# A change to a kernel

A Trainium2 kernel in raw Bass. Each change is traced through the code before it is run; then its result is given, and at the end why.

## The inputs

From the reference program:

~~~python
kernel_name = 'mk_vit_tower_d2_tok_img1024_r4_bfb637'
~~~

The reference program's inputs, by name, type and shape:

~~~text
x: float32 [16, 96, 96, 3]
L0_tok_W_proj: float32 [256, 768]
L0_tok_b_proj: float32 [256]
L0_tok_pos_emb: float32 [36, 256]
L0_attn_W_kqv: float32 [768, 256]
L0_ffn_Wp1: float32 [256, 128]
L0_ffn_bp1: float32 [128]
L0_ffn_Wp2: float32 [128, 8]
L0_ffn_bp2: float32 [8]
L0_ffn_W1: float32 [8, 256, 512]
L0_ffn_b1: float32 [8, 512]
L0_ffn_W2: float32 [8, 512, 256]
L0_ffn_b2: float32 [8, 256]
L0_ffn_Wo: float32 [256, 256]
L0_ffn_bo: float32 [256]
L1_attn_qkv_w: float32 [256, 768]
L1_attn_qkv_b: float32 [768]
L1_attn_out_w: float32 [256, 256]
L1_attn_out_b: float32 [256]
L1_attn_w1: float32 [256, 1024]
L1_attn_b1: float32 [1024]
L1_attn_w2: float32 [1024, 256]
L1_attn_b2: float32 [256]
L1_attn_g1: float32 [256]
L1_attn_be1: float32 [256]
L1_attn_g2: float32 [256]
L1_attn_be2: float32 [256]
L1_ffn_gate_w: float32 [8, 256]
L1_ffn_experts_gate_up: float32 [8, 704, 256]
L1_ffn_experts_down: float32 [8, 256, 352]
L1_ffn_shared_gate_w: float32 [704, 256]
L1_ffn_shared_up_w: float32 [704, 256]
L1_ffn_shared_down_w: float32 [256, 704]
L1_ffn_shared_expert_gate_w: float32 [1, 256]
~~~

## The kernel

This version passes the check below. Parts that the changes do not touch are left out, as marked.

~~~python
from contextlib import ExitStack
import numpy as np
import concourse.bass as bass
from concourse import mybir
F32 = mybir.dt.float32
F32R = mybir.dt.float32r
U32 = mybir.dt.uint32
ALU = mybir.AluOpType
ACT = mybir.ActivationFunctionType
AX = mybir.AxisListType
IMGS, SEQ, EMB, PATCH = 16, 36, 256, 768
TOK = IMGS * SEQ
CH = EMB // 128
HALVES = 2
HT = TOK // HALVES
PAIRS = IMGS // 2
HPAIRS = PAIRS // HALVES
HEADS, HD = 16, 16
CHH = 128 // HD
SLOT = 64
PAD = SLOT - SEQ
KP = PATCH // 128
EXP, FFN = 8, 512
FC = FFN // 128
NAV = 128
DFF = 1024
DC = DFF // 128
# ... lines 28 to 34 stand in the diff
RC = HT // RT
ROUTE = EXP + 1
EPS = 1e-5
DEN_EPS = 1e-6
NEG = -1e30
COLS = {}
_at = 0
for _name, _n in (("b_proj", CH), ("pos", CH * SEQ), ("bp1", 1), ("bp2", EXP), ("bo", CH), ("bq", CH),
                  ("out_b", CH), ("b1", DC), ("b2", CH), ("g1", CH), ("be1", CH), ("g2", CH), ("be2", CH)):
# ... lines 44 to 53 left out
def tower(nc, patches, w_proj, w_kqv, cols, consts, wp1, wp2, w1x, b1x, w2x, b2x, wo,
          qkv_w, kv_b, out_w, ffn_w1, ffn_w2, route_w, moe_gu, moe_down, out):
    with ExitStack() as ctx:
        def sb(name, shape, dt=F32, where=ctx):
            return where.enter_context(nc.sbuf_tensor(name, shape, dt))
        def sem(name):
            return ctx.enter_context(nc.semaphore(name))
        gate_dram = nc.dram_tensor("gate_dram", (ROUTE, TOK), F32, kind="Internal").ap()
        ps = ctx.enter_context(nc.psum_tensor("ps", [128, 8, 512], F32))
# ... lines 63 to 66 left out
        xn = sb("xn", [128, CH, TOK + PAD])
        xs = sb("xs", [128, CH, TOK])
# ... lines 69 to 79 left out
        route_sb = sb("route_sb", [128, CH, ROUTE])
# ... lines 81 to 95 left out
        def col(name, a=0, n=1):
            return vec[:, COLS[name][0] + a:COLS[name][0] + a + n]
        def const(name):
            return cst[:, CONST[name][0]:CONST[name][1]]
        ident = const("ident")
# ... lines 101 to 103 left out
        with ExitStack() as reg:
            fw1 = sb("fw1", [128, CH, DFF], where=reg)
            fw2 = sb("fw2", [128, DC, EMB], where=reg)
            hid = sb("hid", [128, DC, HT], where=reg)
# ... lines 108 to 110 left out
        with ExitStack() as reg:
            hhi = sb("hhi", [128, 2, MC, TOK], F32R, where=reg)
            hlo = sb("hlo", [128, 2, MC, TOK], F32R, where=reg)
        holdC = sb("holdC", [128, 9216])
        with ExitStack() as reg:
            X = sb("X", [128, KP, TOK], where=reg)
# ... lines 117 to 128 left out
        with ExitStack() as reg:
            gate = sb("gate", [128, ROUTE, TOK], where=reg)
            xhi = sb("xhi", [128, CH, TOK], F32R, where=reg)
            xlo = sb("xlo", [128, CH, TOK], F32R, where=reg)
# ... lines 133 to 136 left out
        with ExitStack() as reg:
            guhi = sb("guhi", [128, 2, GU], F32R, where=reg)
            gulo = sb("gulo", [128, 2, GU], F32R, where=reg)
            dnhi = sb("dnhi", [128, 2, DOWN], F32R, where=reg)
            dnlo = sb("dnlo", [128, 2, DOWN], F32R, where=reg)
            guraw = sb("guraw", [128, 2, GU], where=reg)
            dnraw = sb("dnraw", [128, 2, DOWN], where=reg)
            sil = sb("sil", [128, 2, 2, HT], where=reg)
            prod = sb("prod", [128, 2, HT], where=reg)
            wrows = sb("wrows", [ROUTE, TOK], where=reg)
            rlog = sb("rlog", [ROUTE, TOK], where=reg)
# ... lines 148 to 157 left out
        S = {}
        for name in (
            "patch_in", "cols_in", "const_in", "kqv_in", "wp_in", "qkv_in", "wout_in", "wo_in", "kvb_in",
            "wp1_in", "wp2_in", "b1_in", "b2_in", "route_in", "w1a_in", "w2a_in", "fw_in",
            "setup", "act_setup", "pool_setup", "dve_step", "act_step", "pool_step",
            "tok_mm", "h_ready", "mean_mm", "centred", "squared", "var_mm", "rstd_ready", "normed",
            "qk_mm", "q_ready", "kx_dve", "kx_act", "v_mm", "v_ready",
            "score_mm", "biased", "row_max", "shifted", "exped", "prob_ready", "prob_mm", "pT_ready", "pv_mm", "attn_added",
            "p1_mm", "p1_act", "p2_mm", "p2_logit", "p2_exp", "pick_ready", "hot_mm", "hot_ready",
            "w1_copied", "w2_copied", "f1_mm", "f1_gelu", "f1_t", "f1_T_ready", "f2_mm", "f2_ready", "f2_t", "r_ready",
# ... lines 168 to 180 stand in the diff
        rmx = sb("rmx", [RT, HALVES, RC, 8])
        rix = sb("rix", [RT, HALVES, RC, 8], U32)
        rixf = sb("rixf", [RT, HALVES, RC, 8])
        rsum = sb("rsum", [RT, HALVES, RC])
        rm2 = sb("rm2", [RT, HALVES, RC, EXP])
        def half(t):
            return slice(t * HT, (t + 1) * HT)
# ... lines 188 to 193 left out
        def _(sp):
            sp.dma_start(cst[:, :], consts).then_inc(S["const_in"], 16)
            sp.dma_start(vec[:, :], cols).then_inc(S["cols_in"], 16)
            sp.dma_start(wp[:, :, :], w_proj).then_inc(S["wp_in"], 16)
            sp.dma_start(X[:, :, :], patches).then_inc(S["patch_in"], 16)
            sp.dma_start(kqv[:, :, :], w_kqv).then_inc(S["kqv_in"], 16)
            sp.dma_start(w1a[:, :, :, :], w1x).then_inc(S["w1a_in"], 16)
            sp.dma_start(w2a[:, :, :, :], w2x).then_inc(S["w2a_in"], 16)
            sp.dma_start(wo_sb[:, :, :], wo).then_inc(S["wo_in"], 16)
            sp.wait_ge(S["score_mm"], PAIRS)
            sp.dma_start(qkv[:, :, :], qkv_w).then_inc(S["qkv_in"], 16)
            sp.dma_start(kvb[:, :], kv_b.partition_broadcast(128)).then_inc(S["kvb_in"], 16)
            sp.dma_start(wout[:, :, :], out_w).then_inc(S["wout_in"], 16)
            sp.dma_start(fw1[:, :, :], ffn_w1).then_inc(S["fw_in"], 16)
            sp.dma_start(fw2[:, :, :], ffn_w2).then_inc(S["fw_in"], 16)
            sp.wait_ge(S["w1_copied"], IMGS)
            sp.wait_ge(S["w2_copied"], IMGS)
            for e in range(BLOCKS):
                if e >= 2:
                    sp.wait_ge(S["w_hi"], 3 * (e - 1))
                    sp.wait_ge(S["w_lo"], 3 * (e - 1))
                sp.dma_start(guraw[:, e % 2, :], moe_gu[e]).then_inc(raw_in[e % 2], 16)
# ... lines 216 to 222 stand in the diff
        def _(pool):
            pool.dma_start(wp1_sb[:, :, :], wp1).then_inc(S["wp1_in"], 16)
            pool.dma_start(wp2_sb[:, :], wp2).then_inc(S["wp2_in"], 16)
            pool.dma_start(b1_sb[:, :], b1x).then_inc(S["b1_in"], 16)
            pool.dma_start(b2_sb[:, :], b2x).then_inc(S["b2_in"], 16)
            pool.dma_start(route_sb[:, :, :], route_w).then_inc(S["route_in"], 16)
            pool.memset(eps[:, :], EPS).then_inc(S["pool_setup"], 1)
            pool.memset(xn[:, :, TOK:], 0.0).then_inc(S["pool_setup"], 1)
# ... lines 231 to 234 left out
            for p in range(PAIRS):
                pool.wait_ge(S["row_max"], p + 1)
                s = sc[:, p % 2, :].rearrange("p (h k) -> p h k", k=SEQ)
                pool.tensor_tensor(s, s, top[:, p % 2, :].unsqueeze(2).to_broadcast([128, HEADS, SEQ]),
                                   ALU.subtract).then_inc(S["shifted"], 1)
            pool.wait_ge(S["f1_mm"], PAIRS)
            pool.wait_ge(S["f2_mm"], PAIRS)
            pool.memset(vx[:, :, :, 128:], 1.0).then_inc(S["pool_setup"], 1)
            pool.memset(xp[:, :, :], 0.0).then_inc(S["pool_setup"], 1)
            pool.wait_ge(S["w_rows"], HALVES)
# ... lines 245 to 262 stand in the diff
            steps = [0]
            def link(ins):
                steps[0] += 1
                ins.then_inc(S["act_step"], 1)
                act.wait_ge(S["act_step"], steps[0])
            def square(k, t):
                n = HALVES * k + t
                act.wait_ge(S["centred"], n + 1)
                act.activation(sq[:, :, half(t)], xc[:, :, half(t)], ACT.Square).then_inc(S["squared"], 1)
            def inverse_root(k, t):
                n = HALVES * k + t
                act.wait_ge(S["var_mm"], n + 1)
                link(act.activation(rstd[:, half(t)], ps[:, 4 * t + 1, 0:HT], ACT.Ln, bias=eps[:, :]))
                act.activation(rstd[:, half(t)], rstd[:, half(t)], ACT.Exp, scale=-0.5).then_inc(S["rstd_ready"], 1)
            def norm(k):
                for t in range(HALVES):
                    square(k, t)
                for t in range(HALVES):
                    inverse_root(k, t)
# ... lines 282 to 285 left out
            for t in range(HALVES):
                act.wait_ge(S["qk_mm"], 2 * t + 1)
                act.activation(q[:, :, half(t)], ps[:, 4 * t + 2:4 * t + 4, 0:HT], ACT.Copy,
                               scale=float(EMB) ** -0.5).then_inc(S["q_ready"], 1)
                act.wait_ge(S["qk_mm"], 2 * t + 2)
                for g in range(CHH):
                    last = act.activation(kx[:, t, 1, g, :], ps[:, 4 * t + 1, 0:HT], ACT.Copy,
                                          scale=const("head")[:, g:g + 1])
                last.then_inc(S["kx_act"], 1)
            act.wait_ge(S["pool_setup"], 5)
            for t in range(HALVES):
                act.wait_ge(S["v_mm"], t + 1)
                for b in range(2):
                    for o in range(2):
                        i0 = 8 * t + 4 * b
                        src = ps[64 * o:64 * o + 64, 4 * t + 2 + b, :].rearrange("p (i d) -> p i d", d=HD)
# ... lines 302 to 305 left out
            def turned_probs(p):
# ... lines 307 to 309 left out
                src = ps[:, 4:6, :].rearrange("p b (j i s) -> p (b j) i s", j=4, i=2)
# ... lines 311 to 313 left out
            for p in range(PAIRS + 2):
                if p >= 2:
                    turned_probs(p - 2)
                if p < PAIRS:
                    act.wait_ge(S["shifted"], p + 1)
                    act.activation(sc[:, p % 2, :], sc[:, p % 2, :], ACT.Exp).then_inc(S["exped"], 1)
            norm(1)
            for t in range(HALVES):
                act.wait_ge(S["p1_mm"], t + 1)
                act.activation(act8[:, t, :], ps[:, 4 * t, 0:8], ACT.Gelu, bias=col("bp1")).then_inc(S["p1_act"], 1)
# ... lines 324 to 327 left out
            def second_matrix(p):
                act.wait_ge(S["pick_ready"], p // HPAIRS + 1)
                if p >= 2:
                    act.wait_ge(S["f2_mm"], p - 1)
# ... lines 332 to 337 left out
            for p in range(PAIRS + 3):
                if p < PAIRS:
                    act.wait_ge(S["f1_mm"], p + 1)
                    if p >= 2:
                        act.wait_ge(S["f1_t"], p - 1)
                    act.activation(hg[:, p % 2, :], ps[:, p % 2, :], ACT.Gelu).then_inc(S["f1_gelu"], 1)
                if p >= 3:
                    act.wait_ge(S["f2_mm"], p - 2)
# ... lines 346 to 354 left out
            for t in range(HALVES):
# ... lines 356 to 359 left out
                act.activation(xs[:, :, half(t)], xs[:, :, half(t)], ACT.Exp).then_inc(S["lq_exp"], 1)
            for p in range(PAIRS + 3):
                if p < PAIRS:
                    act.wait_ge(S["k_min"], p + 1)
                    act.activation(ke[:, p % 2, 0:EMB], ke[:, p % 2, 0:EMB], ACT.Exp).then_inc(S["k_exp"], 1)
                if p >= 3:
                    act.wait_ge(S["y_t"], p - 2)
                    src = ps[:, 6 + (p - 3) % 2, 0:2 * 128].rearrange("p (c i s) -> p c i s", c=CH, i=2)
                    dst = yT[:, :, 2 * (p - 3) * SEQ:2 * (p - 2) * SEQ].rearrange("p c (i s) -> p c i s", i=2)
                    for c in range(CH):
# ... lines 370 to 425 stand in the diff
            def link(ins):
                steps[0] += 1
                ins.then_inc(S["dve_step"], 1)
                dve.wait_ge(S["dve_step"], steps[0])
            def centre(k, t, src):
                n = HALVES * k + t
                dve.wait_ge(S["mean_mm"], n + 1)
                mean = ps[:, 4 * t, 0:HT].unsqueeze(1).to_broadcast([128, CH, HT])
                dve.tensor_tensor(xc[:, :, half(t)], src[:, :, half(t)], mean, ALU.subtract).then_inc(S["centred"], 1)
            def scale(k, t, out_ap, gain=None):
                n = HALVES * k + t
                dve.wait_ge(S["rstd_ready"], n + 1)
                by = rstd[:, half(t)].unsqueeze(1).to_broadcast([128, CH, HT])
                dve.wait_ge(S["centred"], n + 1)
                if gain is None:
                    dve.tensor_tensor(out_ap[:, :, half(t)], xc[:, :, half(t)], by, ALU.mult)\
                       .then_inc(S["normed"], 1)
                else:
                    g, b = gain
                    link(dve.tensor_tensor(out_ap[:, :, half(t)], xc[:, :, half(t)], by, ALU.mult))
                    for c in range(CH):
# ... lines 447 to 452 stand in the diff
            for t in range(HALVES):
                dve.wait_ge(S["tok_mm"], t + 1)
                for c in range(CH):
                    pos = col("pos", c * SEQ, SEQ).unsqueeze(1).to_broadcast([128, HT // SEQ, SEQ])
                    dve.scalar_tensor_tensor(
                        out=h[:, c, half(t)].rearrange("p (i s) -> p i s", s=SEQ),
                        in0=ps[:, 4 * t + 2 + c, 0:HT].rearrange("p (i s) -> p i s", s=SEQ),
                        scalar=col("b_proj", c), in1=pos, op0=ALU.add, op1=ALU.add).then_inc(S["h_ready"], 1)
# ... lines 461 to 510 left out
            for t in range(HALVES):
# ... lines 512 to 514 left out
                dve.tensor_scalar(nmx[:, t:t + 1], mx8[:, t, 0:1], -1.0, None, ALU.mult).then_inc(S["p2_logit"], 1)
            for t in range(HALVES):
# ... lines 517 to 520 left out
                dve.max_index(pick[:, t, :], mx8[:, t, :], pr8[:, t, :]).then_inc(S["pick_ready"], 1)
                dve.wait_ge(S["pick_ready"], t + 1)
                link(dve.tensor_copy(pickf[:, t:t + 1], pick[:, t, 0:1]))
                dve.tensor_scalar(hot[:, t, :], const("iota")[0:8], pickf[:, t:t + 1], None, ALU.is_equal)\
# ... lines 525 to 531 left out
            for p in range(PAIRS + 4):
                if p < PAIRS:
                    dve.wait_ge(S["pick_ready"], p // HPAIRS + 1)
                    for i in range(2):
                        if i == 0 and p == 0:
                            dve.wait_ge(S["pv_mm"], PAIRS)
                        if i == 0 and p >= 2:
                            dve.wait_ge(S["f1_mm"], p - 1)
# ... lines 540 to 543 left out
                if 1 <= p <= PAIRS:
                    dve.wait_ge(S["f1_t"], p)
                    if p >= 3:
                        dve.wait_ge(S["f2_mm"], p - 2)
# ... lines 548 to 550 left out
                if p >= 4:
                    dve.wait_ge(S["f2_t"], p - 3)
                    src = ps[:, 6 + p % 2, 0:2 * 128].rearrange("p (c i s) -> p c i s", c=CH, i=2)
# ... lines 554 to 574 left out
            for t in range(HALVES):
                dve.wait_ge(S["normed"], 2 * HALVES + t + 1)
                centre(3, t, rT)
            for t in range(HALVES):
                scale(3, t, xn, ("g1", "be1"))
                dve.wait_ge(S["normed"], 3 * HALVES + t + 1)
# ... lines 581 to 599 left out
            def keys(p):
# ... lines 601 to 606 left out
                dve.tensor_tensor(kf[:, p % 2, 0:EMB], kv[:, 0:EMB], kvb[:, 0:EMB], ALU.add).then_inc(S["k_ready"], 1)
                dve.tensor_tensor(vx[:, p % 2, :, 0:128], kv[:, EMB:].rearrange("p (c n) -> p c n", c=CH),
                                  kvb[:, EMB:].rearrange("p (c n) -> p c n", c=CH), ALU.add).then_inc(S["v2_ready"], 1)
                dve.wait_ge(S["k_ready"], p + 1)
                dve.tensor_scalar(ke[:, p % 2, 0:EMB], kf[:, p % 2, 0:EMB], 0.0, None, ALU.min).then_inc(S["k_min"], 1)
            def keys_b(p):
                dve.wait_ge(S["k_exp"], p + 1)
                dve.scalar_tensor_tensor(out=kf[:, p % 2, 0:EMB], in0=kf[:, p % 2, 0:EMB], scalar=0.0,
                                         in1=ke[:, p % 2, 0:EMB], op0=ALU.max, op1=ALU.add).then_inc(S["kf_ready"], 1)
# ... lines 616 to 645 left out
            for t in range(HALVES):
                dve.wait_ge(S["out_mm"], t + 1)
                dve.tensor_tensor(xs[:, :, half(t)], xs[:, :, half(t)], ps[:, 4 * t + 2:4 * t + 4, 0:HT], ALU.add)\
                   .then_inc(S["x_ready"], 1)
            for t in range(HALVES):
                dve.wait_ge(S["x_ready"], t + 1)
                centre(4, t, xs)
            for t in range(HALVES):
                scale(4, t, xn, ("g2", "be2"))
            for t in range(HALVES):
# ... lines 656 to 706 stand in the diff
                for n, (lo, hi, raw) in enumerate((
                        (gulo[:, e % 2, :], guhi[:, e % 2, :], guraw[:, e % 2, :]),
                        (dnlo[:, e % 2, 0:2 * EMB], dnhi[:, e % 2, 0:2 * EMB], dnraw[:, e % 2, 0:2 * EMB]),
                        (dnlo[0:96, e % 2, 2 * EMB:], dnhi[0:96, e % 2, 2 * EMB:], dnraw[0:96, e % 2, 2 * EMB:]))):
# ... lines 711 to 745 stand in the diff
                for k in range(ks):
                    last = pe.matmul(ps[:, bank, 0:HT], w[:, k, 128 * m:128 * m + 128], x[:, k, half(t)],
                                     start=(k == 0), stop=(k == ks - 1))
                return last
            def mean(k, t, src):
                for c in range(CH):
                    last = pe.matmul(ps[:, 4 * t, 0:HT], ones_mean, src[:, c, half(t)], start=(c == 0),
                                     stop=(c == CH - 1))
                last.then_inc(S["mean_mm"], 1)
            def variance(k, t):
                pe.wait_ge(S["squared"], HALVES * k + t + 1)
                for c in range(CH):
                    last = pe.matmul(ps[:, 4 * t + 1, 0:HT], ones_mean, sq[:, c, half(t)], start=(c == 0),
                                     stop=(c == CH - 1))
                last.then_inc(S["var_mm"], 1)
# ... lines 761 to 773 left out
            for t in range(HALVES):
                pe.wait_ge(S["normed"], t + 1)
# ... lines 776 to 782 left out
            pe.wait_ge(S["normed"], HALVES)
# ... lines 784 to 839 left out
            for t in range(HALVES):
                pe.wait_ge(S["normed"], HALVES + t + 1)
# ... lines 842 to 850 left out
            for t in range(HALVES):
                pe.wait_ge(S["hot_ready"], t + 1)
                pe.transpose(ps[0:EXP, 4 * t, 16:24], hot[:, t, :], ident[0:8, 0:8]).then_inc(S["hot_mm"], 1)
# ... lines 854 to 856 left out
            def rows_up(p):
# ... lines 858 to 866 left out
                last.then_inc(S["f1_mm"], 1)
# ... lines 868 to 874 left out
            def rows_down(p):
# ... lines 876 to 886 left out
                last.then_inc(S["f2_mm"], 1)
# ... lines 888 to 904 left out
            pe.wait_ge(S["r_ready"], PAIRS)
# ... lines 906 to 914 left out
            for t in range(HALVES):
                pe.wait_ge(S["normed"], 2 * HALVES + t + 1)
# ... lines 917 to 920 left out
            for t in range(HALVES):
                pe.wait_ge(S["normed"], 3 * HALVES + t + 1)
# ... lines 923 to 977 left out
            pe.wait_ge(S["yT_ready"], PAIRS)
# ... lines 979 to 981 left out
                last.then_inc(S["out_mm"], 1)
            for t in range(HALVES):
                pe.wait_ge(S["x_ready"], t + 1)
                mean(4, t, xs)
# ... lines 986 to 1062 stand in the diff
    return np.ascontiguousarray(w.reshape(k // 128, 128, m).transpose(1, 0, 2))
def kernel(**inp):
    import concourse.bacc as bacc
    from concourse.bass_utils import run_bass_kernel_spmd
    a = {k: np.asarray(v) for k, v in inp.items()}
    side = 96 // 16
    x = a["x"].reshape(IMGS, side, 16, side, 16, 3).transpose(2, 4, 5, 0, 1, 3).reshape(PATCH, TOK)
    kqv = a["L0_attn_W_kqv"].T
# ... lines 1071 to 1092 left out
    alibi = np.where(rel[:, None, :] > 0, np.float32(NEG), slopes[None, :, None] * rel[:, None, :])
    both = np.zeros((128, HEADS * SEQ), np.float32)
    both[0:SEQ] = both[64:64 + SEQ] = alibi.reshape(SEQ, -1)
    fix("alibi", both)
    part = np.arange(128)[:, None] // HD
    fix("head", part == np.arange(CHH)[None])
    fix("block", np.concatenate([part == np.arange(128)[None] // HD, part == np.arange(CHH)[None]], 1))
    fix("iota", np.arange(EXP)[None])
    w1 = a["L0_ffn_W1"].reshape(EXP, CH, 128, FFN).transpose(2, 0, 1, 3)
# ... lines 1102 to 1111 stand in the diff
            down[e, :rows, m] = d[r0:r0 + rows]
    route = np.concatenate([a["L1_ffn_gate_w"], a["L1_ffn_shared_expert_gate_w"]], 0).T
    arrays = {
        "patches": wt(x), "w_proj": wt(a["L0_tok_W_proj"].T), "w_kqv": wt(np.concatenate([kqv[:, :2 * EMB], v], 1)),
        "cols": cols, "consts": consts, "wp1": wt(a["L0_ffn_Wp1"]), "wp2": a["L0_ffn_Wp2"],
# ... lines 1117 to 1119 left out
        "moe_gu": gu, "moe_down": down.reshape(BLOCKS, 128, DOWN),
# ... lines 1121 to 1129 left out
~~~

## The check

Each version is built for the chip and then run in the instruction-level simulator with its race detector on. The run must end, and the outputs must be finite and agree with the reference within bounds. A version can fail by a data race, a semaphore race, a deadlock, NaN or inf, wrong values, a read of memory that it has not written, or a refusal by the build. The simulator fills memory that was never written with NaN and refuses most reads of bytes that still belong to an earlier tile.

## Change 1, to the kernel above

~~~diff
--- before.py
+++ after.py
@@ -28,7 +28,9 @@
 MOE_I = 352
 MCH = [(0, 128), (128, 128), (256, 96)]
 MC = len(MCH)
-BLOCKS = EXP + 2
+SHARED = 2
+BLOCKS = SHARED + EXP
+STEPS = 2 * MC
 GU = CH * 2 * MOE_I
 DOWN = MC * EMB
 RT = 96
@@ -168,13 +170,14 @@
             "wo_mm", "ffn_added",
             "lq_mm", "slotted", "lq_min", "lq_relu", "lq_exp", "lq_ready", "kv_mm", "k_ready", "k_min", "k_exp", "kf_ready", "v2_ready", "state_mm", "state_ready",
             "y_mm", "y_ready", "y_t", "yT_ready", "out_mm", "x_ready",
-            "up_mm", "up_gelu", "ff_mm", "ff_added",
-            "x_hi", "x_lo", "r_mm", "r_copied", "r_t", "r_max", "r_exp", "r_w", "r_back", "w_rows", "gate_in", "gate_out",
-            "g_mm", "u_mm", "silu", "gated", "h_mul", "h_hi", "h_lo", "down_mm", "raw_used", "w_hi", "w_lo",
+            "up_mm", "up_gelu", "ff_k_mm", "ff_mm", "ff_added",
+            "x_hi", "x_lo", "r_mm", "r_copied", "r_t", "r_max", "r_exp", "r_w", "r_back", "w_rows", "gate_out", "shared_added",
+            "g_mm", "u_mm", "silu", "gated", "h_mul", "h_hi", "h_lo", "down_mm", "last_down", "w_hi", "w_lo",
             "moe_added", "stored",
         ):
             S[name] = sem(name)
         raw_in = [sem(f"raw_in{i}") for i in range(2)]
+        gate_in = [sem(f"gate_in{e}") for e in range(ROUTE)]
         rtok = sb("rtok", [RT, HALVES, RC, ROUTE])
         rex = sb("rex", [RT, HALVES, RC, ROUTE])
         rw = sb("rw", [RT, HALVES, RC, ROUTE])
@@ -216,7 +219,7 @@
                 sp.dma_start(dnraw[:, e % 2, 0:2 * EMB], moe_down[e, :, 0:2 * EMB]).then_inc(raw_in[e % 2], 16)
                 sp.dma_start(dnraw[0:96, e % 2, 2 * EMB:], moe_down[e, 0:96, 2 * EMB:]).then_inc(raw_in[e % 2], 16)
             for c in range(CH):
-                sp.wait_ge(S["moe_added"], HALVES * (c + 1))
+                sp.wait_ge(S["moe_added"], c + 1)
                 sp.dma_start(out[:, c, :], xs[:, c, :]).then_inc(S["stored"], 16)
             sp.wait_ge(S["stored"], 16 * CH)
         @block.gpsimd
@@ -245,18 +248,17 @@
             pool.wait_ge(S["f2_mm"], PAIRS)
             pool.dma_start(gate_dram, wrows[:, :]).then_inc(S["gate_out"], 16)
             pool.wait_ge(S["gate_out"], 16)
-            for e in range(ROUTE):
-                pool.dma_start(gate[:, e, :], gate_dram[e, :].partition_broadcast(128)).then_inc(S["gate_in"], 16)
-            pool.wait_ge(S["gate_in"], 16 * ROUTE)
-            n = 0
-            for e in range(BLOCKS):
+            for e in (0, EXP) + tuple(range(1, EXP)):
+                pool.dma_start(gate[:, e, :], gate_dram[e, :].partition_broadcast(128)).then_inc(gate_in[e], 16)
+            n = STEPS * SHARED
+            for e in range(SHARED, BLOCKS):
+                pool.wait_ge(gate_in[e - SHARED], 16)
                 for m, (_, rows) in enumerate(MCH):
                     for t in range(HALVES):
                         pool.wait_ge(S["silu"], n + 1)
-                        if n >= 2:
-                            pool.wait_ge(S["h_mul"], n - 1)
+                        pool.wait_ge(S["h_mul"], n - 1)
                         pool.tensor_tensor(sil[0:rows, 1, n % 2, :], sil[0:rows, 0, n % 2, :],
-                                           gate[0:rows, min(e, EXP), half(t)], ALU.mult).then_inc(S["gated"], 1)
+                                           gate[0:rows, e - SHARED, half(t)], ALU.mult).then_inc(S["gated"], 1)
                         n += 1
         @block.scalar
         def _(act):
@@ -370,56 +372,67 @@
                         last = act.activation(dst[:, c], src[:, c, :, 0:SEQ], ACT.Copy)
                     last.then_inc(S["yT_ready"], 1)
             norm(4)
-            for t in range(HALVES):
-                for m in range(DC):
-                    act.wait_ge(S["up_mm"], DC * t + m + 1)
-                    if t == 1 and m == 0:
-                        act.wait_ge(S["ff_mm"], 1)
-                    act.activation(hid[:, m, :], ps[:, 4 * t + m % 2, 0:HT], ACT.Gelu,
-                                   bias=col("b1", m)).then_inc(S["up_gelu"], 1)
+            def split_weights(e, part):
+                if part == 0:
+                    act.wait_ge(raw_in[e % 2], 48 * (e // 2 + 1))
+                    if e >= 2:
+                        act.wait_ge(S["down_mm"], e - 1)
+                rows = 96 if part == 2 else 128
+                hi, raw = ((guhi[:, e % 2, :], guraw[:, e % 2, :]),
+                           (dnhi[:, e % 2, 0:2 * EMB], dnraw[:, e % 2, 0:2 * EMB]),
+                           (dnhi[0:96, e % 2, 2 * EMB:], dnraw[0:96, e % 2, 2 * EMB:]))[part]
+                act.activation(hi, raw, ACT.Copy).then_inc(S["w_hi"], 1)
+            for s in range(HALVES * DC):
+                t, m = s // DC, s % DC
+                act.wait_ge(S["up_mm"], s + 1)
+                if t == 1:
+                    act.wait_ge(S["ff_k_mm"], s - DC + 1)
+                act.activation(hid[:, m, :], ps[:, 4 * t + m % 2, 0:HT], ACT.Gelu,
+                               bias=col("b1", m)).then_inc(S["up_gelu"], 1)
+                if 1 <= s <= 3:
+                    split_weights(0, s - 1)
+                if s == DC + 4:
+                    square(5, 0)
             act.preload_act_table_set("natural_log_exp_and_others")
-            norm(5)
-            for t in range(HALVES):
+            inverse_root(5, 0)
+            square(5, 1)
+            def copy_logits(t):
                 act.wait_ge(S["r_mm"], t + 1)
-                act.activation(rlog[:, half(t)], ps[0:ROUTE, 4 * t, 0:HT], ACT.Copy).then_inc(S["r_copied"], 1)
-            for t in range(HALVES):
-                act.wait_ge(S["r_max"], t + 1)
-                act.activation(rex[:, t, :, :], rtok[:, t, :, :], ACT.Exp).then_inc(S["r_exp"], 1)
-            for t in range(HALVES):
-                act.wait_ge(S["r_back"], t + 1)
-                act.activation(wrows[:, half(t)], ps[0:ROUTE, 4 * t + 2, 0:HT], ACT.Copy).then_inc(S["w_rows"], 1)
-            def split_weights(e):
-                act.wait_ge(raw_in[e % 2], 48 * (e // 2 + 1))
-                if e >= 2:
-                    act.wait_ge(S["down_mm"], e - 1)
-                act.activation(guhi[:, e % 2, :], guraw[:, e % 2, :], ACT.Copy).then_inc(S["w_hi"], 1)
-                act.activation(dnhi[:, e % 2, 0:2 * EMB], dnraw[:, e % 2, 0:2 * EMB], ACT.Copy).then_inc(S["w_hi"], 1)
-                act.activation(dnhi[0:96, e % 2, 2 * EMB:], dnraw[0:96, e % 2, 2 * EMB:], ACT.Copy)\
-                   .then_inc(S["w_hi"], 1)
-            split_weights(0)
+                act.activation(rlog[:, half(t)], ps[0:ROUTE, 6 + t, 0:HT], ACT.Copy).then_inc(S["r_copied"], 1)
+            copy_logits(0)
+            inverse_root(5, 1)
             def high_part(n):
-                e, m, t = n // (2 * MC), n // 2 % MC, n % 2
+                e, m, t = n // STEPS, n // 2 % MC, n % 2
                 rows = MCH[m][1]
                 act.wait_ge(S["h_mul"], n + 1)
                 if e >= 2 and m == 0 and t == 0:
                     act.wait_ge(S["down_mm"], e - 1)
                 act.activation(hhi[0:rows, e % 2, m, half(t)], prod[0:rows, n % 2, :], ACT.Copy)\
                    .then_inc(S["h_hi"], 1)
-            n = 0
-            for e in range(BLOCKS):
-                for m, (_, rows) in enumerate(MCH):
-                    for t in range(HALVES):
-                        act.wait_ge(S["g_mm"], n + 1)
-                        if n >= 2:
-                            act.wait_ge(S["gated"], n - 1)
-                        act.activation(sil[0:rows, 0, n % 2, :], ps[0:rows, 4 + 2 * (n % 2), 0:HT], ACT.Silu)\
-                           .then_inc(S["silu"], 1)
-                        if n >= 1:
-                            high_part(n - 1)
-                        n += 1
-                    if m == 1 and e + 1 < BLOCKS:
-                        split_weights(e + 1)
-            high_part(n - 1)
+            for n in range(STEPS * BLOCKS):
+                e, m, t = n // STEPS, n // 2 % MC, n % 2
+                rows = MCH[m][1]
+                act.wait_ge(S["g_mm"], n + 1)
+                if 2 <= n < STEPS * SHARED + 2:
+                    act.wait_ge(S["h_mul"], n - 1)
+                if n >= STEPS * SHARED + 2:
+                    act.wait_ge(S["gated"], n - STEPS * SHARED - 1)
+                act.activation(sil[0:rows, 0, n % 2, :], ps[0:rows, 2 * (n % 2), 0:HT], ACT.Silu)\
+                   .then_inc(S["silu"], 1)
+                if n >= 1:
+                    high_part(n - 1)
+                if n == 0:
+                    copy_logits(1)
+                if n == 2:
+                    act.wait_ge(S["r_max"], 1)
+                    act.activation(rex[:, :, :, :], rtok[:, :, :, :], ACT.Exp).then_inc(S["r_exp"], 1)
+                if n == 6:
+                    for u in range(HALVES):
+                        act.wait_ge(S["r_back"], u + 1)
+                        act.activation(wrows[:, half(u)], ps[0:ROUTE, 6 + u, 0:HT], ACT.Copy).then_inc(S["w_rows"], 1)
+                if m >= 1 and e + 1 < BLOCKS and n % STEPS >= 3:
+                    split_weights(e + 1, n % STEPS - 3)
+            high_part(STEPS * BLOCKS - 1)
         @block.vector
         def _(dve):
             steps = [0]
@@ -447,6 +460,12 @@
                         last = dve.tensor_scalar(out_ap[:, c, half(t)], out_ap[:, c, half(t)], col(g, c), col(b, c),
                                                  ALU.mult, ALU.add)
                     last.then_inc(S["normed"], 1)
+            def split_tokens(t):
+                dve.wait_ge(S["normed"], 5 * HALVES + t + 1)
+                dve.tensor_copy(xhi[:, :, half(t)], xn[:, :, half(t)]).then_inc(S["x_hi"], 1)
+                dve.wait_ge(S["x_hi"], t + 1)
+                dve.tensor_tensor(xlo[:, :, half(t)], xn[:, :, half(t)], xhi[:, :, half(t)].bitcast(F32),
+                                  ALU.subtract).then_inc(S["x_lo"], 1)
             dve.wait_ge(S["cols_in"], 16)
             dve.wait_ge(S["const_in"], 16)
             dve.tensor_scalar(bo3[:, :], col("bo", 0, CH), 0.3, None, ALU.mult).then_inc(S["setup"], 1)
@@ -656,51 +675,6 @@
                 for c in range(CH):
                     link(dve.scalar_tensor_tensor(out=h[:, c, half(t)], in0=xs[:, c, half(t)], scalar=col("b2", c),
                                                   in1=h[:, c, half(t)], op0=ALU.add, op1=ALU.add))
-            for t in range(HALVES):
-                dve.wait_ge(S["ff_mm"], t + 1)
-                dve.tensor_tensor(h[:, :, half(t)], h[:, :, half(t)], ps[:, 4 * t + 2:4 * t + 4, 0:HT], ALU.add)\
-                   .then_inc(S["ff_added"], 1)
-            for t in range(HALVES):
-                dve.wait_ge(S["ff_added"], t + 1)
-                centre(5, t, h)
-            for t in range(HALVES):
-                scale(5, t, xn)
-                dve.wait_ge(S["normed"], 5 * HALVES + t + 1)
-                dve.wait_ge(S["f1_mm"], PAIRS)
-                dve.wait_ge(S["f2_mm"], PAIRS)
-                dve.tensor_copy(xhi[:, :, half(t)], xn[:, :, half(t)]).then_inc(S["x_hi"], 1)
-                dve.wait_ge(S["x_hi"], t + 1)
-                dve.tensor_tensor(xlo[:, :, half(t)], xn[:, :, half(t)], xhi[:, :, half(t)].bitcast(F32),
-                                  ALU.subtract).then_inc(S["x_lo"], 1)
-            for t in range(HALVES):
-                dve.wait_ge(S["r_t"], t + 1)
-                src = ps[0:RT, 4 * t + 1, 0:RC * ROUTE].rearrange("p (c e) -> p c e", c=RC)
-                link(dve.tensor_reduce(rsum[:, t, :], src[:, :, 0:EXP], AX.X, ALU.max))
-                dve.tensor_tensor(rtok[:, t, :, 0:EXP], src[:, :, 0:EXP],
-                                  rsum[:, t, :].unsqueeze(2).to_broadcast([RT, RC, EXP]), ALU.subtract)
-                dve.tensor_scalar(rtok[:, t, :, EXP:], src[:, :, EXP:], -1.0, None, ALU.mult).then_inc(S["r_max"], 1)
-            for t in range(HALVES):
-                dve.wait_ge(S["r_exp"], t + 1)
-                link(dve.tensor_reduce(rsum[:, t, :], rex[:, t, :, 0:EXP], AX.X, ALU.add))
-                link(dve.reciprocal(rsum[:, t, :], rsum[:, t, :]))
-                link(dve.tensor_tensor(rex[:, t, :, 0:EXP], rex[:, t, :, 0:EXP],
-                                       rsum[:, t, :].unsqueeze(2).to_broadcast([RT, RC, EXP]), ALU.mult))
-                for c in range(RC):
-                    last = dve.max(rmx[:, t, c, :], rex[:, t, c, 0:EXP])
-                link(last)
-                for c in range(RC):
-                    last = dve.max_index(rix[:, t, c, :], rmx[:, t, c, :], rex[:, t, c, 0:EXP])
-                link(last)
-                link(dve.tensor_copy(rixf[:, t, :, :], rix[:, t, :, :]))
-                for c in range(RC):
-                    dve.tensor_scalar(rm2[:, t, c, :], const("iota")[0:RT], rixf[:, t, c, 1:2], None, ALU.is_equal)
-                    last = dve.tensor_scalar(rw[:, t, c, 0:EXP], const("iota")[0:RT], rixf[:, t, c, 0:1], None,
-                                             ALU.is_equal)
-                link(last)
-                link(dve.tensor_tensor(rm2[:, t, :, :], rm2[:, t, :, :], rw[:, t, :, 0:EXP], ALU.add))
-                link(dve.tensor_tensor(rw[:, t, :, 0:EXP], rm2[:, t, :, :], rex[:, t, :, 0:EXP], ALU.mult))
-                link(dve.tensor_scalar(rw[:, t, :, EXP:], rex[:, t, :, EXP:], 1.0, None, ALU.add))
-                dve.reciprocal(rw[:, t, :, EXP:], rw[:, t, :, EXP:]).then_inc(S["r_w"], 1)
             def split_weights(e):
                 if e >= 2:
                     dve.wait_ge(S["down_mm"], e - 1)
@@ -711,35 +685,95 @@
                     dve.wait_ge(S["w_hi"], 3 * e + n + 1)
                     dve.tensor_tensor(lo, raw, hi.bitcast(F32), ALU.subtract).then_inc(S["w_lo"], 1)
             split_weights(0)
+            for t in range(HALVES):
+                dve.wait_ge(S["ff_mm"], t + 1)
+                dve.tensor_tensor(h[:, :, half(t)], h[:, :, half(t)], ps[:, 4 * t + 2:4 * t + 4, 0:HT], ALU.add)\
+                   .then_inc(S["ff_added"], 1)
+                dve.wait_ge(S["ff_added"], t + 1)
+                centre(5, t, h)
+                if t == 1:
+                    continue
+                scale(5, 0, xn)
+                split_tokens(0)
+            scale(5, 1, xn)
+            split_tokens(1)
+            def router_max():
+                src = ps[0:RT, 4, 0:HALVES * RC * ROUTE].rearrange("p (t c e) -> p t c e", t=HALVES, c=RC)
+                dve.wait_ge(S["r_t"], 1)
+                link(dve.tensor_reduce(rsum[:, :, :], src[:, :, :, 0:EXP], AX.X, ALU.max))
+                link(dve.tensor_tensor(rtok[:, :, :, 0:EXP], src[:, :, :, 0:EXP],
+                                       rsum[:, :, :].unsqueeze(3).to_broadcast([RT, HALVES, RC, EXP]), ALU.subtract))
+                dve.tensor_scalar(rtok[:, :, :, EXP:], src[:, :, :, EXP:], -1.0, None, ALU.mult)\
+                   .then_inc(S["r_max"], 1)
+            def router_probs():
+                dve.wait_ge(S["r_exp"], 1)
+                link(dve.tensor_reduce(rsum[:, :, :], rex[:, :, :, 0:EXP], AX.X, ALU.add))
+                link(dve.reciprocal(rsum[:, :, :], rsum[:, :, :]))
+                link(dve.tensor_tensor(rex[:, :, :, 0:EXP], rex[:, :, :, 0:EXP],
+                                       rsum[:, :, :].unsqueeze(3).to_broadcast([RT, HALVES, RC, EXP]), ALU.mult))
+                link(dve.tensor_scalar(rw[:, :, :, EXP:], rex[:, :, :, EXP:], 1.0, None, ALU.add))
+                link(dve.reciprocal(rw[:, :, :, EXP:], rw[:, :, :, EXP:]))
+            def router_top():
+                cells = [(t, c) for t in range(HALVES) for c in range(RC)]
+                for t, c in cells:
+                    last = dve.max(rmx[:, t, c, :], rex[:, t, c, 0:EXP])
+                link(last)
+                for t, c in cells:
+                    last = dve.max_index(rix[:, t, c, :], rmx[:, t, c, :], rex[:, t, c, 0:EXP])
+                link(last)
+                link(dve.tensor_copy(rixf[:, :, :, :], rix[:, :, :, :]))
+            def router_weights():
+                full = [RT, HALVES, RC, EXP]
+                iota = const("iota")[0:RT].unsqueeze(1).unsqueeze(1).to_broadcast(full)
+                link(dve.tensor_tensor(rm2[:, :, :, :], iota, rixf[:, :, :, 1:2].to_broadcast(full), ALU.is_equal))
+                link(dve.tensor_tensor(rw[:, :, :, 0:EXP], iota, rixf[:, :, :, 0:1].to_broadcast(full), ALU.is_equal))
+                link(dve.tensor_tensor(rm2[:, :, :, :], rm2[:, :, :, :], rw[:, :, :, 0:EXP], ALU.add))
+                dve.tensor_tensor(rw[:, :, :, 0:EXP], rm2[:, :, :, :], rex[:, :, :, 0:EXP], ALU.mult)\
+                   .then_inc(S["r_w"], 1)
+            def add_shared():
+                dve.wait_ge(S["down_mm"], SHARED)
+                dve.wait_ge(gate_in[EXP], 16)
+                for t in range(HALVES):
+                    rows = ps[:, 4 + t:8:2, 0:HT]
+                    link(dve.tensor_tensor(xs[:, :, half(t)], rows, gate[:, EXP, half(t)].unsqueeze(1).to_broadcast(
+                        [128, CH, HT]), ALU.mult))
+                    last = dve.tensor_tensor(h[:, :, half(t)], h[:, :, half(t)], xs[:, :, half(t)], ALU.add)
+                last.then_inc(S["shared_added"], 1)
             def low_part(n):
-                e, m, t = n // (2 * MC), n // 2 % MC, n % 2
+                e, m, t = n // STEPS, n // 2 % MC, n % 2
                 rows = MCH[m][1]
                 dve.wait_ge(S["h_hi"], n + 1)
                 dve.tensor_tensor(hlo[0:rows, e % 2, m, half(t)], prod[0:rows, n % 2, :],
                                   hhi[0:rows, e % 2, m, half(t)].bitcast(F32), ALU.subtract)\
                    .then_inc(S["h_lo"], 1)
-            n = 0
-            for e in range(BLOCKS):
-                for m, (_, rows) in enumerate(MCH):
-                    for t in range(HALVES):
-                        dve.wait_ge(S["gated"], n + 1)
-                        dve.wait_ge(S["u_mm"], n + 1)
-                        if n >= 2:
-                            dve.wait_ge(S["h_hi"], n - 1)
-                            dve.wait_ge(S["h_lo"], n - 1)
-                        dve.tensor_tensor(prod[0:rows, n % 2, :], sil[0:rows, 1, n % 2, :],
-                                          ps[0:rows, 5 + 2 * (n % 2), 0:HT], ALU.mult).then_inc(S["h_mul"], 1)
-                        if n >= 1:
-                            low_part(n - 1)
-                        n += 1
-                    if m == 1 and e + 1 < BLOCKS:
-                        split_weights(e + 1)
-            low_part(n - 1)
+            between = {1: router_max, 3: router_probs, 4: router_top, 5: router_weights,
+                       STEPS * SHARED + 3: add_shared}
+            for n in range(STEPS * BLOCKS):
+                e, m, t = n // STEPS, n // 2 % MC, n % 2
+                rows = MCH[m][1]
+                if e < SHARED:
+                    dve.wait_ge(S["silu"], n + 1)
+                else:
+                    dve.wait_ge(S["gated"], n - STEPS * SHARED + 1)
+                dve.wait_ge(S["u_mm"], n + 1)
+                if n >= 2:
+                    dve.wait_ge(S["h_hi"], n - 1)
+                    dve.wait_ge(S["h_lo"], n - 1)
+                dve.tensor_tensor(prod[0:rows, n % 2, :], sil[0:rows, 0 if e < SHARED else 1, n % 2, :],
+                                  ps[0:rows, 1 + 2 * (n % 2), 0:HT], ALU.mult).then_inc(S["h_mul"], 1)
+                if n >= 1:
+                    low_part(n - 1)
+                if n in between:
+                    between[n]()
+                if n % STEPS == 3 and e + 1 < BLOCKS:
+                    split_weights(e + 1)
+            low_part(STEPS * BLOCKS - 1)
+            dve.wait_ge(S["shared_added"], 1)
             for c in range(CH):
-                for t in range(HALVES):
-                    dve.wait_ge(S["down_mm"], BLOCKS)
-                    dve.tensor_tensor(xs[:, c, half(t)], h[:, c, half(t)], ps[:, 2 * c + t, 0:HT], ALU.add)\
-                       .then_inc(S["moe_added"], 1)
+                dve.wait_ge(S["last_down"], c + 1)
+                dve.tensor_tensor(xs[:, c, :].rearrange("p (t n) -> p t n", t=HALVES),
+                                  h[:, c, :].rearrange("p (t n) -> p t n", t=HALVES),
+                                  ps[:, 4 + 2 * c:6 + 2 * c, 0:HT], ALU.add).then_inc(S["moe_added"], 1)
         @block.tensor
         def _(pe):
             def dense(bank, w, m, x, t, ks=CH):
@@ -986,77 +1020,97 @@
             for t in range(HALVES):
                 variance(4, t)
             pe.wait_ge(S["fw_in"], 32)
-            for t in range(HALVES):
-                pe.wait_ge(S["normed"], 4 * HALVES + t + 1)
-                for m in range(DC):
+            for s in range(HALVES * DC + 2):
+                if s < HALVES * DC:
+                    t, m = s // DC, s % DC
+                    if m == 0:
+                        pe.wait_ge(S["normed"], 4 * HALVES + t + 1)
                     if m >= 2:
-                        pe.wait_ge(S["up_gelu"], DC * t + m - 1)
+                        pe.wait_ge(S["up_gelu"], s - 1)
                     dense(4 * t + m % 2, fw1, m, xn, t).then_inc(S["up_mm"], 1)
-                pe.wait_ge(S["up_gelu"], DC * (t + 1))
-                for m in range(CH):
-                    for k in range(DC):
+                if s >= 2:
+                    t, k = (s - 2) // DC, (s - 2) % DC
+                    pe.wait_ge(S["up_gelu"], s - 1)
+                    for m in range(CH):
                         last = pe.matmul(ps[:, 4 * t + 2 + m, 0:HT], fw2[:, k, 128 * m:128 * m + 128], hid[:, k, :],
                                          start=(k == 0), stop=(k == DC - 1))
-                last.then_inc(S["ff_mm"], 1)
-            for t in range(HALVES):
-                pe.wait_ge(S["ff_added"], t + 1)
-                mean(5, t, h)
-            for t in range(HALVES):
-                variance(5, t)
-            pe.wait_ge(S["route_in"], 16)
-            for t in range(HALVES):
+                    if k == DC - 1:
+                        last.then_inc(S["ff_mm"], 1)
+                    else:
+                        last.then_inc(S["ff_k_mm"], 1)
+                if s == DC + 3:
+                    pe.wait_ge(S["ff_added"], 1)
+                    mean(5, 0, h)
+                if s == DC + 5:
+                    variance(5, 0)
+            def logits(t):
                 pe.wait_ge(S["normed"], 5 * HALVES + t + 1)
                 for k in range(CH):
-                    last = pe.matmul(ps[0:ROUTE, 4 * t, 0:HT], route_sb[:, k, :], xn[:, k, half(t)], start=(k == 0),
+                    last = pe.matmul(ps[0:ROUTE, 6 + t, 0:HT], route_sb[:, k, :], xn[:, k, half(t)], start=(k == 0),
                                      stop=(k == CH - 1))
                 last.then_inc(S["r_mm"], 1)
-            for t in range(HALVES):
-                pe.wait_ge(S["r_copied"], t + 1)
-                for c in range(RC):
-                    a = t * HT + RT * c
-                    last = pe.transpose(ps[0:RT, 4 * t + 1, ROUTE * c:ROUTE * c + ROUTE], rlog[:, a:a + RT],
+            def turn_logits():
+                pe.wait_ge(S["r_copied"], HALVES)
+                for c in range(HALVES * RC):
+                    last = pe.transpose(ps[0:RT, 4, ROUTE * c:ROUTE * c + ROUTE], rlog[:, RT * c:RT * c + RT],
                                         ident[0:ROUTE, 0:ROUTE])
                 last.then_inc(S["r_t"], 1)
-            for t in range(HALVES):
-                pe.wait_ge(S["r_w"], t + 1)
-                for c in range(RC):
-                    last = pe.transpose(ps[0:ROUTE, 4 * t + 2, RT * c:RT * c + RT], rw[:, t, c, :], ident[0:RT, 0:RT])
-                last.then_inc(S["r_back"], 1)
-            pe.wait_ge(S["w_rows"], HALVES)
-            pe.wait_ge(S["x_lo"], HALVES)
-            def exact(bank, rows, whi, wlo, xh, xl, first, final):
+            def turn_weights():
+                pe.wait_ge(S["r_w"], 1)
+                for t in range(HALVES):
+                    for c in range(RC):
+                        last = pe.transpose(ps[0:ROUTE, 6 + t, RT * c:RT * c + RT], rw[:, t, c, :],
+                                            ident[0:RT, 0:RT])
+                    last.then_inc(S["r_back"], 1)
+            pe.wait_ge(S["ff_added"], 2)
+            mean(5, 1, h)
+            pe.wait_ge(S["route_in"], 16)
+            logits(0)
+            variance(5, 1)
+            def exact(bank, whi, wlo, xh, xl, first, final):
                 pe.matmul(bank, whi, xh, start=first, stop=False)
                 pe.matmul(bank, wlo, xh, start=False, stop=False)
                 return pe.matmul(bank, whi, xl, start=False, stop=final)
             def down(e):
-                pe.wait_ge(S["h_lo"], 2 * MC * (e + 1))
+                pe.wait_ge(S["h_lo"], STEPS * (e + 1))
                 pe.wait_ge(S["w_lo"], 3 * (e + 1))
+                if e == 0:
+                    pe.wait_ge(S["w_rows"], HALVES)
+                if e == SHARED:
+                    pe.wait_ge(S["shared_added"], 1)
                 for c in range(CH):
                     for m, (_, rows) in enumerate(MCH):
                         o = EMB * m + 128 * c
                         for t in range(HALVES):
-                            last = exact(ps[:, 2 * c + t, 0:HT], 128, dnhi[0:rows, e % 2, o:o + 128],
+                            last = exact(ps[:, 4 + 2 * c + t, 0:HT], dnhi[0:rows, e % 2, o:o + 128],
                                          dnlo[0:rows, e % 2, o:o + 128], hhi[0:rows, e % 2, m, half(t)],
-                                         hlo[0:rows, e % 2, m, half(t)], e == 0 and m == 0,
-                                         e == BLOCKS - 1 and m == MC - 1)
-                last.then_inc(S["down_mm"], 1)
-            n = 0
-            for e in range(BLOCKS):
-                pe.wait_ge(S["w_lo"], 3 * e + 1)
-                for m, (r0, rows) in enumerate(MCH):
-                    for t in range(HALVES):
-                        if n >= 2:
-                            pe.wait_ge(S["h_mul"], n - 1)
-                        for u, done in enumerate(("g_mm", "u_mm")):
-                            for k in range(CH):
-                                o = 2 * MOE_I * k + MOE_I * u + r0
-                                last = exact(ps[0:rows, 4 + 2 * (n % 2) + u, 0:HT], rows, guhi[:, e % 2, o:o + rows],
-                                             gulo[:, e % 2, o:o + rows], xhi[:, k, half(t)], xlo[:, k, half(t)],
-                                             k == 0, k == CH - 1)
-                            last.then_inc(S[done], 1)
-                        n += 1
-                    if m == 0 and e >= 1:
-                        down(e - 1)
+                                         hlo[0:rows, e % 2, m, half(t)], e in (0, SHARED) and m == 0,
+                                         e in (SHARED - 1, BLOCKS - 1) and m == MC - 1)
+                    if e == BLOCKS - 1:
+                        last.then_inc(S["last_down"], 1)
+                if e < BLOCKS - 1:
+                    last.then_inc(S["down_mm"], 1)
+            between = {0: lambda: logits(1), 1: turn_logits, 6: turn_weights}
+            for n in range(STEPS * BLOCKS):
+                e, m, t = n // STEPS, n // 2 % MC, n % 2
+                r0, rows = MCH[m]
+                if n % STEPS == 0:
+                    pe.wait_ge(S["w_lo"], 3 * e + 1)
+                if n < HALVES:
+                    pe.wait_ge(S["x_lo"], n + 1)
+                if n >= 2:
+                    pe.wait_ge(S["h_mul"], n - 1)
+                for u, done in enumerate(("g_mm", "u_mm")):
+                    for k in range(CH):
+                        o = 2 * MOE_I * k + MOE_I * u + r0
+                        last = exact(ps[0:rows, 2 * (n % 2) + u, 0:HT], guhi[:, e % 2, o:o + rows],
+                                     gulo[:, e % 2, o:o + rows], xhi[:, k, half(t)], xlo[:, k, half(t)],
+                                     k == 0, k == CH - 1)
+                    last.then_inc(S[done], 1)
+                if n in between:
+                    between[n]()
+                if n % STEPS == 1 and e >= 1:
+                    down(e - 1)
             down(BLOCKS - 1)
 def wt(w):
     k, m = w.shape
@@ -1102,10 +1156,10 @@
     w2 = a["L0_ffn_W2"].reshape(EXP, FC, 128, EMB).transpose(2, 0, 1, 3)
     qkv = a["L1_attn_qkv_w"]
     sg, su, sd = (a["L1_ffn_shared_" + n + "_w"] for n in ("gate", "up", "down"))
-    gu = [a["L1_ffn_experts_gate_up"][e] for e in range(EXP)]
-    gu += [np.concatenate([sg[s:s + MOE_I], su[s:s + MOE_I]], 0) for s in (0, MOE_I)]
+    gu = [np.concatenate([sg[s:s + MOE_I], su[s:s + MOE_I]], 0) for s in (0, MOE_I)]
+    gu += [a["L1_ffn_experts_gate_up"][e] for e in range(EXP)]
     gu = np.stack([wt(g.T).reshape(128, GU) for g in gu])
-    dn = [a["L1_ffn_experts_down"][e].T for e in range(EXP)] + [sd.T[s:s + MOE_I] for s in (0, MOE_I)]
+    dn = [sd.T[s:s + MOE_I] for s in (0, MOE_I)] + [a["L1_ffn_experts_down"][e].T for e in range(EXP)]
     down = np.zeros((BLOCKS, 128, MC, EMB), np.float32)
     for e, d in enumerate(dn):
         for m, (r0, rows) in enumerate(MCH):
~~~

### Trace

1. The diff, hunk by hunk.
 - Constants: `SHARED = 2`, `BLOCKS = 10` as before, `STEPS = 6`.
 - Semaphores: adds `ff_k_mm`, `shared_added`, `last_down` and nine `gate_in{e}`; drops `gate_in` and `raw_used`.
 - SP: output waits on `moe_added` become `c + 1`.
 - Pool: gate rows load in order 0, 8, 1..7 on separate semaphores; gating covers only n = 12..59.
 - ACT: `split_weights(e, part)` is cut into three and spread over steps. The GELU loop is flattened, norm 5 interleaved, the router copies after `copy_logits(0)` placed inside the expert loop, and SiLU reads bank `2 * (n % 2)`.
 - DVE: the router is batched over both halves, placed by a `between` table, and `add_shared` is new. The product reads bank `1 + 2 * (n % 2)`.
 - PE: up and down FFN matmuls are interleaved; logits use banks 6 and 7, turned logits bank 4, down accumulators banks 4..7.
 - Host: shared blocks come first in `gu` and `dn`.

2. FFN loop on PE and ACT. For s = 0..15 the up product goes to bank `4 * t + m % 2`, with `pe.wait_ge(S["up_gelu"], s - 1)` for m >= 2. At s = 2 that is 1, the GELU that emptied bank 0. For t = 1, banks 4 and 5 start after `normed` 10, which follows both earlier readers.
 Can ACT overwrite `hid[:, m, :]` too early? At s = 8 it waits `ff_k_mm` 1, the k = 0 product of half 0. At s = 15 it waits 8, but half 0 gives only 7. The eighth is half 1, k = 0, issued at PE s = 10 with `up_gelu` 9, later than half 0's k = 7. The Trainium skill's TensorE page states that matmuls complete in program order, so slot 7 is free and the wait is reachable.

3. Norm 5. PE at s = 11 waits `ff_added` 1 and writes the mean into bank 0, whose last GELU was s = 6. DVE needs `ff_mm` 1, given at PE s = 9. ACT squares at s = 12 on `centred` 11; PE takes the variance at s = 13 on `squared` 11. Half 1 runs `ff_added` 2, mean, `centred` 12, square, logits(0), variance. ACT has the matching order: inverse root 0, square 1, copy_logits(0), inverse root 1. No cycle here.
 Does `scale(5, 0, xn)` overwrite a live `xn` half? Half 0 was last read by the up products of s <= 7, before `ff_mm` 1. It closes on that wait.

4. First weight split. ACT does parts 0, 1, 2 at s = 1, 2, 3, so `w_hi` reaches 3. DVE's `split_weights(0)` precedes its `ff_added` work and waits `w_hi` 1, 2, 3. None of ACT's s <= 3 steps needs DVE's new work, so it proceeds. Whatever `guhi` shares addresses with in the left-out regions cannot be checked from the printed lines.

5. Removed `f1_mm` and `f2_mm` waits before `xhi`. DVE reaches `split_tokens(0)` only after `ff_mm` 1, a PE matmul far behind every `rows_up` and `rows_down` matmul. In-order completion covers the removed waits.

6. Expert loop, first trips.
 - PE n = 0 waits `w_lo` 1 and `x_lo` 1, then writes banks 0 and 1, and then logits(1) into bank 7 after `normed` 12. Banks 6 and 7 were emptied by `ff_added` 2.
 - ACT n = 0: SiLU, then copy_logits(1).
 - DVE n = 0: product, `h_mul` 1.
 - PE n = 1: banks 2 and 3, then six transposes into bank 4, columns 9c, after `r_copied` 2.
 - ACT n = 1: SiLU, then `high_part(0)` on `h_mul` 1.
 - DVE n = 1: product (`h_mul` 2), `low_part(0)`, `router_max` on `r_t` 1.
 - ACT n = 2: `g_mm` 3, `h_mul` 1, SiLU, `high_part(1)` on `h_mul` 2, then Exp on `r_max` 1.
 - DVE n = 2: product, `h_mul` 3, `low_part(1)`.
 All of these waits can be met.

7. Second weight split: do ACT's three spread parts agree with DVE's single call?
 DVE at n = 3 makes its product, so `h_mul` = 4, then does `low_part(2)` and `router_probs`. Then `if n % STEPS == 3 and e + 1 < BLOCKS:` calls `split_weights(1)`. That helper's loop waits `dve.wait_ge(S["w_hi"], 3 * e + n + 1)` with its own n = 0, 1, 2: values 4, 5, 6.
 ACT, in order:
 - n = 3: `high_part(2)` on `h_mul` 3, then part 0, `w_hi` = 4.
 - n = 4: `high_part(3)` on `h_mul` 4, which DVE gave before its split, then part 1, `w_hi` = 5.
 - n = 5: SiLU waits `h_mul` 4 and `g_mm` 6. PE n = 5 waits only `h_mul` 4, so that passes. Then `if n >= 1: high_part(n - 1)` runs `high_part(4)`, whose first wait is `act.wait_ge(S["h_mul"], n + 1)`, that is 5. Part 2 comes after it: `split_weights(e + 1, n % STEPS - 3)`.
 `h_mul` 5 is the product of DVE n = 4, which follows DVE's whole `split_weights(1)`. DVE is held at `w_hi` 6, which ACT gives only after `h_mul` 5. ACT waits for DVE and DVE for ACT.

8. Could another increment break the cycle? `w_hi` is raised only in ACT's `split_weights`: three for block 0 and two so far for block 1, total 5. `h_mul` is raised only by the DVE product, total 4. The Trainium skill says the ScalarE and VectorE queues are strict FIFO, so neither engine passes its blocked wait. The removed ACT code gave all three parts together after m = 1, at n = 3, just where DVE asks for them. The old arrangement therefore did not meet this, and the cycle comes from the spreading.

9. Remaining places. Pool's `h_mul` wait at n = 12 is 11 and its `silu` wait 13. The ACT SiLU wait at n = 14 is `gated` 1, matching pool's n = 12. `add_shared` at DVE n = 15 needs `down_mm` 2, issued by PE after n = 13; PE's down(2), issued after n = 19, needs `shared_added` 1. Banks 4..7 are first written by down(0) after `w_rows` 2, which follows the readers of 6 and 7; bank 4's reader `router_max` precedes `r_w`. The batched router operands have three free dims and one PSUM input at most. Output waits `c + 1` match one `moe_added` per c. Host blocks and `gate` index `e - SHARED` agree. No other fault is seen.

10. Weighing. The wait cycle of step 7 depends on no timing: `w_hi` stops at 5 and `h_mul` at 4 on every schedule. No race or illegal operand was found before it. The forecast is a hang in the first expert block, with PE soon stopped at n = 6 on `w_lo` 4 or `h_mul` 5, and no output stored.

Verdict before the run: it deadlocks (chance of passing: 3 in 100).

### Result

The version deadlocked.

~~~text
DeadlockException: Deadlock detected!
simulate(): machine quiescent with 43 timeline(s) still parked — deadlock:
  core 0 I-153: parked on SemWait { wait: SyncWait { sync_type: semaphore, id: 201, ant_name: Some("w_rows"), wait_mode: sem_ge_imm, wait_value: Some(2), wait_reg: None }, receive_overhead_ns: 8 }
  core 0 I-2108: parked on SemWait { wait: SyncWait { sync_type: semaphore, id: 213, ant_name: Some("w_hi"), wait_mode: sem_ge_imm, wait_value: Some(6), wait_reg: None }, receive_overhead_ns: 7 }
  core 0 I-3682: parked on SemWait { wait: SyncWait { sync_type: semaphore, id: 208, ant_name: Some("h_mul"), wait_mode: sem_ge_imm, wait_value: Some(5), wait_reg: None }, receive_overhead_ns: 29 }
~~~

## Trying a fix

Step 7 already found it: I-2108 is DVE's `w_hi` 6, I-3682 is ACT's `h_mul` 5 in `high_part(4)`; I-153 is Pool's `w_rows` 2, a consequence. The list prints only three of 43. DVE's split must follow its product of trip 4; trip 5 suits.

~~~diff
--- before.py
+++ after.py
@@ -766,5 +766,5 @@
                 if n in between:
                     between[n]()
-                if n % STEPS == 3 and e + 1 < BLOCKS:
+                if n % STEPS == 5 and e + 1 < BLOCKS:
                     split_weights(e + 1)
             low_part(STEPS * BLOCKS - 1)
~~~

At DVE trip 5 the product of trip 4 has already raised `h_mul` to 5, so ACT can finish part 2 and `w_hi` reaches 6. PE's trip 6 then gets `w_lo` 4. Later blocks repeat this order, and `down_mm` still guards slot reuse. The remaining risk is a fault the hang hid: a race over shared addresses in left-out lines, the batched router, or the split accumulators. The printed waits show none, so passing is likely. Chance of passing: 85 in 100.

The patched version passed the check.

The run confirms that DVE's split at `n % STEPS == 5` ends the hang and shows no second fault in the simulator; it was not run on a chip. It cures the wait cycle, giving up the early start of DVE's split: all its parts wait for trip 5. "I-3682 is ACT's `h_mul` 5" is unproven: PE at n = 6 also waits `h_mul` 5, and the number above DVE's I-2108 suggests PE. "DVE's split must follow its product of trip 4" is too strong: only its part 2 must, and starting ACT's parts one trip earlier would do too, by the code.

## Why change 1 failed

A wait for a batch can be met only if none of the batch's increments stands behind a wait that only the waiting engine's own later work can meet. The rule comes from the code's waits, with the strict FIFO queues that the Trainium skill's page on PSUM gives ScalarE and VectorE. Before the change, ACT's three parts stood together after `high_part(2)`, so the batch needed no later product of DVE. A chip would hang too (not run).

The trace in hindsight. The forecast was right, and step 7 decided it; step 8's totals, 5 and 4, recount correctly.
Step 10 is loose in "on `w_lo` 4 or `h_mul` 5": DVE has finished parts 0 and 1 of block 1, so `w_lo` is 5 and PE at n = 6 passes that wait; it stops at `h_mul` 5.
Step 4 left open what `guhi` shares in left-out regions; the patched version keeps the block 0 split at s = 1, 2, 3, so its pass settles that doubt for the simulator. It equally bears out the "No other fault is seen" of step 9 there.

To carry over. When one engine's batch of increments is spread over loop steps while the consumer still waits for the whole batch in one step, check whether any later part sits behind a wait that only the consumer's later work can meet.
